# A change to a kernel

A Trainium2 kernel in raw Bass. Each change is traced through the code before it is run; then its result is given, and at the end why.

## The inputs

From the reference program:

~~~python
kernel_name = 'mk_dlrm_tower_d1_rec_r8_b3a1e7'
~~~

The reference program's inputs, by name, type and shape:

~~~text
dense_ctx: float32 [512, 16]
ids: int32 [512, 26]
tbl_0: float32 [12500, 32]
tbl_1: float32 [1250, 32]
tbl_2: float32 [1250, 32]
tbl_3: float32 [1000, 32]
tbl_4: float32 [12500, 32]
tbl_5: float32 [1000, 32]
tbl_6: float32 [1250, 32]
tbl_7: float32 [1250, 32]
tbl_8: float32 [1000, 32]
tbl_9: float32 [12500, 32]
tbl_10: float32 [1000, 32]
tbl_11: float32 [12500, 32]
tbl_12: float32 [125000, 32]
tbl_13: float32 [1000, 32]
tbl_14: float32 [12500, 32]
tbl_15: float32 [125000, 32]
tbl_16: float32 [12500, 32]
tbl_17: float32 [1000, 32]
tbl_18: float32 [1000, 32]
tbl_19: float32 [125000, 32]
tbl_20: float32 [125000, 32]
tbl_21: float32 [12500, 32]
tbl_22: float32 [1000, 32]
tbl_23: float32 [125000, 32]
tbl_24: float32 [125000, 32]
tbl_25: float32 [12500, 32]
W_top1: float32 [272, 512]
b_top1: float32 [512]
W_top2: float32 [512, 256]
b_top2: float32 [256]
W_top3: float32 [256, 1]
L0_rec_W1: float32 [128, 26, 26]
L0_rec_b1: float32 [128]
L0_rec_W2: float32 [128, 128, 26]
L0_rec_b2: float32 [128]
~~~

## The kernel

This version passes the check below.

~~~python
from contextlib import ExitStack
import concourse.bass as bass
from concourse import mybir
from concourse.alu_op_type import AluOpType as ALU
F32 = mybir.dt.float32
BF16 = mybir.dt.bfloat16
I32 = mybir.dt.int32
ACT = mybir.ActivationFunctionType
AX = mybir.AxisListType
P = 128
NF = 26
NH = NF // 2
K = 32
B = 512
G = B // P
NT = P // 4
PARTS = ((0, NH), (NH, NF - 2), (NF - 2, NF))
Q1 = (NH + 1) // 2
Q2 = NH - Q1
NIN = NH + Q1 * (Q1 - 1) // 2 + Q2 * (Q2 - 1) // 2
SGL = NIN
ONE = SGL + NH
HALF = 64
ACR = HALF
NX = Q1 * Q2
MC = ACR + NX
assert ONE + 2 == HALF
BLK = 4
NB = NT // BLK
XBLK = 8
TB = NB + NT // XBLK
LW = 2 * (HALF + NX)
L3_AT = 1
OH_AT = (4, 6)
WARM_CTX, WARM_VA = 9, 7
RING = 3
MIX = NX + NH * NH
PR = NIN + NX + NIN + 1
PR_ACROSS, PR_OWN, PR_ONE = NIN, NIN + NX, PR - 1
GR = NH * NF + NH * NH
GCH = (127, 128, 126, 126)
GC = len(GCH)
GOFF = tuple(sum(GCH[:i]) for i in range(GC))
assert sum(GCH) == GR and GOFF[2] <= NH * NF and GCH[2] == GCH[3]
H = 128
CTX = 16
SLOTS = P // CTX
CTX_SLOTS = ("hi", "mid", "lo", None, "hi", "mid", "hi", None)
D1, D2 = 512, 256
OH = (3, 5, 8, 10)
OH_G = 1
OCT = 8
OR = 1000 // OCT
M1, M2 = D1 // P, D2 // P
def inner_pairs():
    at, out = NH, []
    for q_first, q_end in ((0, Q1), (Q1, NH)):
        for p in range(q_first, q_end - 1):
            n = q_end - 1 - p
            out.append((at, p, p + 1, n))
            at += n
    assert at == NIN
    return out
def build(nc, a, y):
    with ExitStack() as ctx:
        def sb(name, shape, dt=F32):
            return ctx.enter_context(nc.sbuf_tensor(name, shape, dt))
        def sem(name):
            return ctx.enter_context(nc.semaphore(name))
        idx = sb("idx", [P, G, NF], I32)
        emb = sb("emb", [P, G, NF * K])
        l = sb("l", [P, NT, LW])
        R = sb("r", [P, NT, 4, NF])
        t_in = sb("t_in", [P, NF, P])
        t_ac = sb("t_ac", [P, NH, P])
        gram = sb("gram", [P, GC, P])
        ident = sb("ident", [P, P])
        w1 = sb("w1", [P, NF, NF])
        w2_room = sb("w2_room", [P, NF * PR])
        prod = w2_room[:, :].rearrange("p (j w) -> p j w", w=PR)
        w2t = sb("w2t", [P, NF, H])
        w1s = sb("w1s", [P, 2 * PR + MIX + NX])
        w1p = [w1s[:, 0:PR], w1s[:, PR + MIX + NX:]]
        w1x = [w1s[:, PR:PR + NX], w1s[:, PR + MIX:PR + MIX + NX]]
        w1ab = w1s[:, PR + NX:PR + MIX].rearrange("p (u v) -> p u v", v=NH)
        w1_of = [w1s[:, 0:PR + MIX], w1s[:, PR + NX:]]
        w1g = sb("w1g", [P, GR])
        mix = sb("mix", [P, NF, MIX])
        vh_in = sb("vh_in", [P, NF, P])
        vh_ac = sb("vh_ac", [P, NH, MC])
        v_in = sb("v_in", [P, NF, H])
        v_ac = sb("v_ac", [P, NH, H])
        wg = sb("wg", [P, GC, H])
        rows = sb("rows", [10, P])
        cols = sb("cols", [P, 10])
        kb = sb("kb", [P, 2])
        ctx_in = sb("ctx_in", [P, G, CTX])
        ctx_part = sb("ctx_part", [P, G, CTX], BF16)
        ctx_rest = [sb(f"ctx_rest{i}", [P, G, CTX]) for i in range(2)]
        ctx_x = sb("ctx_x", [P, G, SLOTS, CTX])
        ctx_t = sb("ctx_t", [P, G, P], BF16)
        wt1 = sb("wt1", [P, 2, D1])
        wt1c_in = sb("wt1c_in", [P, D1])
        wt1c_mid = sb("wt1c_mid", [P, D1], BF16)
        wt1c_rest = [sb("wt1c_rest", [P, D1]), wt1c_in]
        wt1c = sb("wt1c", [P, D1], BF16)
        wt2 = sb("wt2", [P, M1, D2])
        z = sb("z", [P, 2, P])
        h1 = sb("h1", [P, M1, P])
        h2 = sb("h2", [P, M2, P])
        yrow = sb("yrow", [1, B])
        octet = sb("octet", [P, len(OH), B - OH_G * P], I32)
        onehot = octet[:, :, :].bitcast(F32)
        small_tbl = sb("small_tbl", [P, len(OH), OCT * K])
        place_in = sb("place_in", [P, G - OH_G, len(OH)], I32)
        place = sb("place", [P, G - OH_G, len(OH)])
        mask = sb("mask", [P, G - OH_G, len(OH), OCT])
        iota_p = sb("iota_p", [P, 1], I32)
        iota_pf = sb("iota_pf", [P, 1])
        iota_a = sb("iota_a", [P, OCT], I32)
        iota_af = sb("iota_af", [P, OCT])
        masked = ctx_x[:, :, :, :].rearrange("p g s c -> p (g s c)").rearrange("p (f a d) -> p f a d", f=2, a=OCT)
        gram_dram = nc.dram_tensor("gram_scratch", [GR, P], F32, kind="Internal").ap()
        ring = [ctx.enter_context(nc.psum_tensor(f"ring{i}", [P, 512], F32)) for i in range(RING)]
        sg = [ctx.enter_context(nc.psum_tensor(f"sg_{x}", [P, 512], F32)) for x in "ab"]
        sgt = [bank[:, 0:NT * NH].rearrange("p (t f) -> p t f", f=NH) for bank in sg]
        zp = [None, ctx.enter_context(nc.psum_tensor("z2p", [P, 512], F32))[:, 0:P]]
        h1p = ctx.enter_context(nc.psum_tensor("h1p", [P, M1, P], F32))
        h2y = ctx.enter_context(nc.psum_tensor("h2y", [P, 4, P], F32))
        h2p, yp = [h2y[:, m, :] for m in range(M2)], h2y[0:1, M2, :]
        h2_tail, y_tail = [h1p[:, 0, :], h2p[1]], zp[1][0:1, :]
        ids_in = sem("ids_in")
        w2_in = sem("w2_in")
        w1_in = sem("w1_in")
        rows_in = sem("rows_in")
        ctx_loaded = sem("ctx_loaded")
        wt_in = sem("wt_in")
        wt1c_loaded = sem("wt1c_loaded")
        gathered = [[sem(f"gathered{g}_{c}") for c in range(3)] for g in range(G)]
        part_in = sem("part_in")
        ident_step = sem("ident_step")
        ctx_split = sem("ctx_split")
        wt1c_split = sem("wt1c_split")
        pre_done = sem("pre_done")
        pre_out = sem("pre_out")
        w1_ready = sem("w1_ready")
        vh_mixed = sem("vh_mixed")
        vh_ready = sem("vh_ready")
        zeroed = sem("zeroed")
        gap_zeroed = sem("gap_zeroed")
        singles = sem("singles")
        singles_out = sem("singles_out")
        r_ready = sem("r_ready")
        pairs = sem("pairs")
        t_done = sem("t_done")
        t_out = sem("t_out")
        gram_a_stored = sem("gram_a_stored")
        gram_b_stored = sem("gram_b_stored")
        gram_in = sem("gram_in")
        z2_done = sem("z2_done")
        z1_done = sem("z1_done")
        z1_ready = sem("z1_ready")
        z2_ready = sem("z2_ready")
        h1_done = sem("h1_done")
        h1_ready = sem("h1_ready")
        h2_done = sem("h2_done")
        h2_ready = sem("h2_ready")
        y_done = sem("y_done")
        y_ready = sem("y_ready")
        y_out = sem("y_out")
        octet_in = sem("octet_in")
        place_loaded = sem("place_loaded")
        small_in = sem("small_in")
        iota_ready = sem("iota_ready")
        octet_step = sem("octet_step")
        onehot_ready = sem("onehot_ready")
        picked = sem("picked")
        masked_ready = sem("masked_ready")
        picked_out = sem("picked_out")
        kb_ready = sem("kb_ready")
        def cut(count, most):
            return [(j, min(most, count - j)) for j in range(0, count, most)]
        pre = [("ctx", 0, 0), ("small", 0, 0)]
        pre += [("mix", x, 1) for x in range(NF)]
        pre += [("wg", 0, 0)]
        EARLY = len(pre)
        pre += [("v_ac", j, n) for j, n in cut(NH, 4)]
        LATE = len(pre)
        pre += [("v_in", j, n) for j, n in cut(NH, 4)]
        LATER = len(pre)
        pre += [("v_in", NH + j, n) for j, n in cut(NH, 4)]
        at = {b: n for n, b in enumerate(pre)}
        turns = [("pre", n) for n in range(EARLY)] + [("t", n) for n in range(TB)]
        def picks(g):
            return [("oh", (g - OH_G) * 2 + k) for k in range(2)] if OH_G <= g < G else []
        turns += [("pre", n) for n in range(EARLY, LATE)] + picks(1)
        turns += [("pre", n) for n in range(LATE, len(pre))] + [("z1", 0)]
        for g in range(1, G):
            for n in range(TB):
                turns += [("t", TB * g + n)]
                if n in OH_AT and picks(g + 1):
                    turns += [picks(g + 1)[OH_AT.index(n)]]
            turns += [("z1", g)]
        turn_of = {t: i for i, t in enumerate(turns)}
        def bank_of(kind, n):
            return ring[turn_of[kind, n] % RING]
        def bank_free(kind, n):
            i = turn_of[kind, n] - RING
            if i < 0:
                return None
            old, m = turns[i]
            return {"pre": pre_out, "t": t_out, "z1": z1_ready, "oh": picked_out}[old], m + 1
        h1_tail = [bank[:, 0:P] for bank in ring if bank is not bank_of("z1", G - 1)] + [bank[:, 0:P] for bank in sg]
        MIX_OUT = [at[("mix", NH - 1, 1)] + 1, at[("mix", NF - 1, 1)] + 1]
        def rows_of(g, f0, f1):
            return sum(not (g >= OH_G and f in OH) for f in range(f0, f1))
        def lc(c, col, n):
            o = c * HALF + col if col < HALF else 2 * HALF + c * NX + col - HALF
            return l[:, :, o:o + n]
        def vcol(c, js, col, n):
            if col < HALF:
                return vh_in[:, js, c * HALF + col:c * HALF + col + n]
            return vh_ac[:, js, c * HALF + col - HALF:c * HALF + col - HALF + n]
        block = ctx.enter_context(nc.Block())
        @block.sync
        def _(sp):
            sp.dma_start(idx[:, :, :], a["ids"].rearrange("(g p) f -> p g f", p=P)).then_inc(ids_in, 16)
            sp.dma_start(w2t[:, :, :], a["L0_rec_W2"]).then_inc(w2_in, 16)
            sp.dma_start(w1[:, :, :], a["L0_rec_W1"]).then_inc(w1_in, 16)
            sp.dma_start(wt1[:, :, :], a["W_top1"][0:2 * P, :].rearrange("(c p) n -> p c n", p=P)).then_inc(wt_in, 16)
            for s in range(SLOTS):
                sp.dma_start(wt1c_in[s * CTX:(s + 1) * CTX, :], a["W_top1"][2 * P:2 * P + CTX, :]).then_inc(wt1c_loaded, 16)
            sp.dma_start(wt2[:, :, :], a["W_top2"].rearrange("(c p) n -> p c n", p=P)).then_inc(wt_in, 16)
            sp.dma_start(octet[0:OR, :, :], a["octet_ids"]).then_inc(octet_in, 16)
            sp.dma_start(place_in[:, :, :], a["place_ids"]).then_inc(place_loaded, 16)
            for i, f in enumerate(OH):
                sp.dma_start(small_tbl[0:OR, i, :], a[f"tbl_{f}"].rearrange("(r a) d -> r (a d)", a=OCT)).then_inc(small_in, 16)
            for g in range(G):
                for c, (f0, f1) in enumerate(PARTS):
                    sp.wait_ge(gathered[g][c], 16 * rows_of(g, f0, f1))
                    sp.sem_inc(part_in, 1)
            sp.wait_ge(y_ready, G)
            sp.dma_start(y.rearrange("b o -> o b"), yrow[:, :]).then_inc(y_out, 16)
            sp.wait_ge(y_out, 16)
        @block.gpsimd
        def _(pool):
            pool.memset(ident[:, :], 0.0).then_inc(ident_step, 1)
            pool.wait_ge(ident_step, 1)
            pool.affine_select(out=ident[:, :], in_=ident[:, :], compare_op=ALU.not_equal, fill=1.0, base=0,
                               pattern=[[-1, P]], channel_multiplier=1).then_inc(ident_step, 1)
            pool.iota(iota_p[:, :], pattern=[[0, 1]], base=0, channel_multiplier=1).then_inc(iota_ready, 1)
            pool.iota(iota_a[:, :], pattern=[[1, OCT]], base=0, channel_multiplier=0).then_inc(iota_ready, 1)
            pool.wait_ge(ids_in, 16)
            for g in range(G):
                for f in range(NF):
                    if g >= OH_G and f in OH:
                        continue
                    part = [c for c, (f0, f1) in enumerate(PARTS) if f0 <= f < f1][0]
                    pool.indirect_dma_start(
                        out=emb[:, g, f * K:(f + 1) * K], out_offset=None, in_=a[f"tbl_{f}"][:, :],
                        in_offset=bass.IndirectOffsetOnAxis(ap=idx[:, g, f:f + 1], axis=0),
                    ).then_inc(gathered[g][part], 16)
        @block.vector
        def _(dve):
            dve.memset(ctx_x[:, :, :, :], 0.0).then_inc(ctx_split, 1)
            for c in range(2):
                dve.memset(lc(c, ONE, 1), 1.0)
                dve.memset(lc(c, ONE + 1, 1), 0.0)
                dve.memset(vh_in[:, c * NH:(c + 1) * NH, c * HALF:(c + 1) * HALF], 0.0)
                dve.memset(vh_in[:, (1 - c) * NH:(2 - c) * NH, c * HALF + SGL:(c + 1) * HALF], 0.0)
            dve.memset(vh_ac[:, :, NX:HALF], 0.0)
            dve.memset(t_ac[P // 4:HALF, :, :], 0.0).then_inc(gap_zeroed, 1)
            dve.wait_ge(ctx_loaded, 16)
            x = ctx_in
            for n, part in enumerate(("hi", "mid", "lo")):
                dve.tensor_copy(ctx_part[:, :, :], x[:, :, :]).then_inc(ctx_split, 1)
                dve.wait_ge(ctx_split, 2 * n + 2)
                for s in range(SLOTS):
                    if CTX_SLOTS[s] == part:
                        last = dve.tensor_copy(ctx_x[:, :, s, :], ctx_part[:, :, :])
                if n < 2:
                    last = dve.tensor_tensor(ctx_rest[n][:, :, :], x[:, :, :], ctx_part[:, :, :], ALU.subtract)
                    x = ctx_rest[n]
                last.then_inc(ctx_split, 1)
                dve.wait_ge(ctx_split, 2 * n + 3)
            dve.memset(R[:, 0:NT // 2, :, :], 0.0)
            dve.wait_ge(w1_in, 16)
            dve.tensor_tensor(w1ab, w1[:, 0:NH, NH:NF], w1[:, NH:NF, 0:NH].rearrange("p v u -> p u v"), ALU.add)
            for c in range(2):
                o = c * NH
                last = dve.tensor_tensor(w1x[c].rearrange("p (u v) -> p u v", v=Q2), w1[:, o:o + Q1, o + Q1:o + NH],
                                         w1[:, o + Q1:o + NH, o:o + Q1].rearrange("p v u -> p u v"), ALU.add)
            last.then_inc(w1_ready, 1)
            dve.wait_ge(w1_ready, 1)
            w1flat = w1[:, :, :].rearrange("p u v -> p (u v)")
            for c in range(2):
                o = c * NH
                d0 = o * (NF + 1)
                pairs_of = w1p[1 - c]
                dve.tensor_copy(pairs_of[:, 0:NH], w1flat[:, d0:d0 + (NH - 1) * (NF + 1) + 1:NF + 1])
                for col, p, q, n in inner_pairs():
                    dve.tensor_tensor(pairs_of[:, col:col + n], w1[:, o + p, o + q:o + q + n],
                                      w1[:, o + q:o + q + n, o + p], ALU.add)
                last = dve.tensor_copy(pairs_of[:, PR_ACROSS:PR_OWN], w1x[c])
            last.then_inc(w1_ready, 1)
            dve.wait_ge(w1_ready, 2)
            for d in range(2):
                last = dve.tensor_copy(w1p[d][:, PR_OWN:PR_ONE], w1p[1 - d][:, 0:NIN])
            last.then_inc(w1_ready, 1)
            wga = w1g[:, 0:NH * NF].rearrange("p (u v) -> p u v", v=NF)
            dve.tensor_copy(wga[:, :, 0:NH], w1[:, 0:NH, 0:NH])
            dve.tensor_copy(wga[:, :, NH:NF], w1ab)
            dve.tensor_copy(w1g[:, NH * NF:GR].rearrange("p (u v) -> p u v", v=NH), w1[:, NH:NF, NH:NF]).then_inc(w1_ready, 1)
            def mixed(c, x0, x1, quarters):
                first, n = (0, NH * NH) if not quarters else (NH * NH, NX)
                if c == 0:
                    first = NX - first if not quarters else 0
                v = mix[:, c * NH + x0:c * NH + x1, first:first + n]
                return v.rearrange("p x (u v) -> p x u v", v=NH if not quarters else Q2)
            def mixed_terms(c):
                dve.wait_ge(pre_out, MIX_OUT[c])
                def m(x, xn, u, un):
                    v = mixed(c, x, x + xn, False)
                    return v[:, :, u:u + un, :] if c == 0 else v[:, :, :, u:u + un].rearrange("p x j u -> p x u j")
                def sums(dst, x, xn, u, un):
                    return dve.tensor_tensor(dst, m(x, xn, u, un), m(u, un, x, xn).rearrange("p q x j -> p x q j"), ALU.add)
                js = slice((1 - c) * NH, (2 - c) * NH)
                for p in range(NH):
                    dve.tensor_copy(vcol(c, js, p, 1).rearrange("p j o -> p (j o)"), m(p, 1, p, 1).rearrange("p a b j -> p (a b j)"))
                for col, p, q, n in inner_pairs():
                    sums(vcol(c, js, col, n).rearrange("p j (x q) -> p x q j", x=1), p, 1, q, n)
                for p in range(Q1):
                    last = sums(vcol(c, slice(0, NH), ACR + p * Q2, Q2).rearrange("p j (x q) -> p x q j", x=1), p, 1, Q1, Q2)
                last.then_inc(vh_mixed, 1)
            def add_unmixed(c):
                dve.wait_ge(pre_out, MIX_OUT[1])
                dve.wait_ge(vh_mixed, c + 1)
                js, w = slice((1 - c) * NH, (2 - c) * NH), prod[:, (1 - c) * NH:(2 - c) * NH, :]
                v, x = vcol(c, js, 0, NIN), vcol(c, slice(0, NH), ACR, NX)
                if c == 0:
                    dve.tensor_copy(vcol(c, js, ONE, 1), w[:, :, PR_ONE:PR])
                dve.tensor_tensor(v, v, w[:, :, 0:NIN], ALU.add)
                dve.tensor_tensor(x, x, w[:, :, PR_ACROSS:PR_OWN], ALU.add).then_inc(vh_ready, 1)
            def own_terms(c):
                for quarter, (x0, x1) in enumerate(((0, Q1), (Q1, NH))):
                    js = slice(c * NH + Q1, c * NH + NH) if quarter == 0 else slice(c * NH, c * NH + Q1)
                    def m(x, xn, u, un):
                        v = mixed(c, x, x + xn, True)
                        u -= x0
                        return v[:, :, u:u + un, :] if quarter == 0 else v[:, :, :, u:u + un].rearrange("p x j u -> p x u j")
                    for p in range(x0, x1):
                        dve.tensor_copy(vcol(c, js, p, 1).rearrange("p j o -> p (j o)"), m(p, 1, p, 1).rearrange("p a b j -> p (a b j)"))
                    for col, p, q, n in inner_pairs():
                        if x0 <= p < x1:
                            last = dve.tensor_tensor(
                                vcol(c, js, col, n).rearrange("p j (x q) -> p x q j", x=1),
                                m(p, 1, q, n), m(q, n, p, 1).rearrange("p q x j -> p x q j"), ALU.add)
                last.then_inc(vh_mixed, 1)
                dve.wait_ge(vh_mixed, 3 + c)
                js, w = slice(c * NH, (c + 1) * NH), prod[:, c * NH:(c + 1) * NH, :]
                v = vcol(c, js, 0, NIN)
                if c == 0:
                    dve.tensor_copy(vcol(c, js, ONE, 1), w[:, :, PR_ONE:PR])
                dve.tensor_tensor(v, v, w[:, :, PR_OWN:PR_ONE], ALU.add).then_inc(vh_ready, 1)
            def one_hot():
                dve.wait_ge(iota_ready, 2)
                dve.wait_ge(octet_in, 16)
                dve.tensor_copy(iota_pf[:, :], iota_p[:, :])
                dve.tensor_copy(iota_af[:, :], iota_a[:, :])
                dve.tensor_scalar(octet[0:OR, :, :], octet[0:OR, :, :], 3, None, ALU.logical_shift_right).then_inc(octet_step, 1)
                dve.wait_ge(place_loaded, 16)
                dve.tensor_scalar(place_in[:, :, :], place_in[:, :, :], OCT - 1, None, ALU.bitwise_and).then_inc(octet_step, 1)
                dve.wait_ge(octet_step, 2)
                dve.tensor_scalar(onehot[0:OR, :, :], octet[0:OR, :, :], iota_pf[0:OR, 0:1], None, ALU.is_equal).then_inc(onehot_ready, 1)
                dve.tensor_copy(place[:, :, :], place_in[:, :, :]).then_inc(octet_step, 1)
                dve.wait_ge(octet_step, 3)
                n = (G - OH_G) * len(OH)
                dve.tensor_tensor(mask[:, :, :, :].rearrange("p g f a -> p (g f) a"),
                                  place[:, :, :].rearrange("p g f -> p (g f)").unsqueeze(2).to_broadcast([P, n, OCT]),
                                  iota_af[:, :].unsqueeze(1).to_broadcast([P, n, OCT]), ALU.is_equal).then_inc(octet_step, 1)
                dve.wait_ge(octet_step, 4)
            def pick(g):
                for kind, n in picks(g):
                    k = n % 2
                    dve.wait_ge(picked, n + 1)
                    src = bank_of("oh", n)[:, :].rearrange("p (f a d) -> p f a d", f=2, a=OCT)
                    pair = mask[:, g - OH_G, 2 * k:2 * k + 2, :].unsqueeze(3).to_broadcast([P, 2, OCT, K])
                    if n > 0:
                        dve.wait_ge(picked_out, n)
                    dve.tensor_tensor(masked, src, pair, ALU.mult).then_inc(masked_ready, 1)
                    dve.wait_ge(masked_ready, n + 1)
                    f0, f1 = OH[2 * k], OH[2 * k + 1]
                    dst = emb[:, g, :].rearrange("p (f d) -> p f d", d=K)[:, f0:f1 + 1:f1 - f0, :]
                    dve.tensor_reduce(dst, masked.rearrange("p f a d -> p f d a"), AX.X, ALU.add).then_inc(picked_out, 1)
            def take_part(g, part):
                f0, f1 = PARTS[part]
                c = f0 // NH
                o = f0 - c * NH
                w = f1 - f0
                dve.wait_ge(part_in, 3 * g + part + 1)
                if part == 0 and picks(g):
                    dve.wait_ge(picked_out, picks(g)[-1][1] + 1)
                dve.transpose(sgt[c][:, :, o:o + w].rearrange("p t f -> p f t"),
                              emb[:, g, f0 * K:f1 * K]).then_inc(singles, 1)
                if g > 0 and part < 2:
                    dve.wait_ge(t_done, TB * g)
                dve.wait_ge(singles, 3 * g + part + 1)
                dve.tensor_copy(lc(c, SGL + o, w), sgt[c][:, :, o:o + w]).then_inc(singles_out, 1)
                if g > 0 and part == 0:
                    dve.wait_ge(t_done, TB * g)
                for q in range(4):
                    s = slice(K * q, K * (q + 1))
                    last = dve.tensor_copy(R[s, :, q, f0:f1], sgt[c][s, :, o:o + w])
                last.then_inc(r_ready, 1)
            def squares(c):
                return dve.tensor_tensor(lc(c, 0, NH), sgt[c], lc(c, SGL, NH), ALU.mult)
            def products(c, runs):
                for col, p, q, n in runs:
                    last = dve.tensor_tensor(lc(c, col, n), sgt[c][:, :, q:q + n],
                                             lc(c, SGL + p, 1).to_broadcast([P, NT, n]), ALU.mult)
                return last
            inner = inner_pairs()
            across = [(ACR + p * Q2, p, Q1, Q2) for p in range(Q1)]
            def build_a(g):
                take_part(g, 0)
                dve.wait_ge(singles_out, 3 * g + 1)
                squares(0)
                products(0, inner + across).then_inc(pairs, 2)
            def build_b(g):
                take_part(g, 1)
                take_part(g, 2)
                dve.wait_ge(singles_out, 3 * g + 3)
                squares(1)
                products(1, inner).then_inc(pairs, 1)
                products(1, across).then_inc(pairs, 1)
            def split_wt1c():
                mid, lo = slice(P // 2, 3 * P // 4), slice(3 * P // 4, P)
                low = slice(P // 2, P)
                dve.wait_ge(wt1c_loaded, 16 * SLOTS)
                dve.tensor_copy(wt1c[:, :], wt1c_in[:, :]).then_inc(wt1c_split, 1)
                dve.wait_ge(wt1c_split, 1)
                dve.tensor_tensor(wt1c_rest[0][low, :], wt1c_in[low, :], wt1c[low, :], ALU.subtract).then_inc(wt1c_split, 1)
                dve.wait_ge(wt1c_split, 2)
                dve.tensor_copy(wt1c[mid, :], wt1c_rest[0][mid, :])
                dve.tensor_copy(wt1c_mid[lo, :], wt1c_rest[0][lo, :]).then_inc(wt1c_split, 1)
                dve.wait_ge(wt1c_split, 3)
                dve.tensor_tensor(wt1c_rest[1][lo, :], wt1c_rest[0][lo, :], wt1c_mid[lo, :], ALU.subtract).then_inc(wt1c_split, 1)
                dve.wait_ge(wt1c_split, 4)
                dve.tensor_copy(wt1c[lo, :], wt1c_rest[1][lo, :]).then_inc(wt1c_split, 1)
            dve.memset(R[:, NT // 2:NT, :, :], 0.0).then_inc(zeroed, 1)
            split_wt1c()
            dve.wait_ge(zeroed, 1)
            one_hot()
            build_a(0)
            mixed_terms(0)
            add_unmixed(0)
            build_b(0)
            mixed_terms(1)
            add_unmixed(1)
            own_terms(0)
            own_terms(1)
            pick(1)
            for g in range(1, G):
                build_a(g)
                build_b(g)
                pick(g + 1)
        @block.tensor
        def _(pe):
            def keep_warm(count):
                for _ in range(count):
                    pe.matmul(h1p[:, 0, :], ident[:, :], ident[:, :], start=True, stop=True)
            def prepare(n):
                kind, c, m = pre[n]
                ps = bank_of("pre", n)
                if bank_free("pre", n):
                    pe.wait_ge(*bank_free("pre", n))
                if kind == "small":
                    pe.wait_ge(rows_in, 16 * 5)
                    last = pe.transpose(ps[:, 0:10], rows[:, :], ident[0:10, 0:10])
                elif kind == "ctx":
                    keep_warm(WARM_CTX)
                    pe.wait_ge(ctx_split, 7)
                    for g in range(G):
                        last = pe.transpose(ps[:, g * P:(g + 1) * P], ctx_x[:, g, :, :].rearrange("p s c -> p (s c)"), ident[:, :])
                elif kind == "mix":
                    if c == 0:
                        pe.wait_ge(w1_ready, 3)
                        pe.wait_ge(pre_out, at[("small", 0, 0)] + 1)
                        pe.wait_ge(w2_in, 16)
                    last = pe.matmul(ps[:, 0:PR + MIX], w2t[:, c, :], w1_of[c // NH], start=True, stop=True)
                elif kind == "wg":
                    pe.wait_ge(w1_ready, 4)
                    for i in range(GC):
                        w = GCH[i]
                        last = pe.transpose(ps[0:w, i * H:(i + 1) * H], w1g[:, GOFF[i]:GOFF[i] + w], ident[:, :])
                else:
                    if kind == "v_ac":
                        pe.wait_ge(vh_ready, 2)
                    else:
                        pe.wait_ge(vh_ready, 3 if c < NH else 4)
                    v = {"v_ac": vh_ac, "v_in": vh_in}[kind]
                    for i in range(m):
                        last = pe.transpose(ps[0:v.shape[2], i * H:(i + 1) * H], v[:, c + i, :], ident[:, :])
                last.then_inc(pre_done, 1)
            def t_block(g, n, first):
                if n == 0:
                    pe.wait_ge(pairs, 4 * g + 3)
                    pe.wait_ge(r_ready, 3 * (g + 1))
                elif n == NB:
                    pe.wait_ge(pairs, 4 * (g + 1))
                pe.wait_ge(*bank_free("t", TB * g + n))
                ps = bank_of("t", TB * g + n)
                if n < NB:
                    for i in range(BLK):
                        t = n * BLK + i
                        last = pe.matmul(ps[:, i * 4 * NF:(i + 1) * 4 * NF], l[:, t, 0:P],
                                         R[:, t, :, :].rearrange("p q f -> p (q f)"), start=True, stop=True)
                else:
                    for i in range(XBLK):
                        t = (n - NB) * XBLK + i
                        s = slice(i * 4 * NH, (i + 1) * 4 * NH)
                        pe.matmul(ps[0:NX, s], l[:, t, P:P + NX], R[:, t, :, NH:NF], start=True, stop=True)
                        last = pe.matmul(ps[HALF:HALF + NX, s], l[:, t, P + NX:LW], R[:, t, :, 0:NH], start=True, stop=True)
                last.then_inc(t_done, 1)
            def look_up(g, ks=(0, 1)):
                for kind, n in [p for p in picks(g) if p[1] % 2 in ks]:
                    if n == 0:
                        pe.wait_ge(onehot_ready, 1)
                        pe.wait_ge(small_in, 16 * len(OH))
                    pe.wait_ge(*bank_free("oh", n))
                    ps = bank_of("oh", n)
                    for i in range(2):
                        f = 2 * (n % 2) + i
                        last = pe.matmul(ps[:, i * OCT * K:(i + 1) * OCT * K], onehot[0:OR, f, (g - OH_G) * P:(g - OH_G + 1) * P],
                                         small_tbl[0:OR, f, :], start=True, stop=True)
                    last.then_inc(picked, 1)
            def gram_part(g):
                pe.wait_ge(gram_in, 48 * (g + 1))
                pe.wait_ge(*bank_free("z1", g))
                for i in range(GC):
                    w = GCH[i]
                    last = pe.matmul(bank_of("z1", g)[:, 0:P], wg[0:w, i, :], gram[0:w, i, :], start=(i == 0), stop=(i == GC - 1))
                last.then_inc(z1_done, 1)
            def z_group(g, first, tail=False):
                def inner(j0, j1, start=False, stop=False):
                    for j in range(j0, j1):
                        last = pe.matmul(zp[1], v_in[:, j, :], t_in[:, j, :], start=(start and j == j0), stop=(stop and j == j1 - 1))
                    return last
                def across(start=False, stop=False):
                    for j in range(NH):
                        last = pe.matmul(zp[1], v_ac[0:MC, j, :], t_ac[0:MC, j, :], start=(start and j == 0), stop=(stop and j == NH - 1))
                    return last
                if first:
                    pe.wait_ge(t_out, TB * (g + 1))
                    pe.wait_ge(pre_out, LATE)
                    across(start=True)
                    for n in range(LATE, LATER):
                        prepare(n)
                    pe.wait_ge(pre_out, LATER)
                    inner(0, NH)
                    for n in range(LATER, len(pre)):
                        prepare(n)
                    gram_part(g)
                    pe.wait_ge(pre_out, len(pre))
                    inner(NH, NF, stop=True).then_inc(z2_done, 1)
                    return
                pe.wait_ge(t_out, TB * g + NB)
                inner(0, NF, start=True)
                pe.wait_ge(t_out, TB * (g + 1))
                if not tail:
                    across(stop=True).then_inc(z2_done, 1)
                    gram_part(g)
                    return
                across(stop=True).then_inc(z2_done, 1)
                gram_part(g)
                pe.wait_ge(z2_ready, g + 1)
                for m in range(M1):
                    pe.matmul(h1_tail[m], wt1c[:, m * P:(m + 1) * P], ctx_t[:, g, :], start=True, stop=False)
                    pe.matmul(h1_tail[m], wt1[:, 1, m * P:(m + 1) * P], z[:, 1, :], start=False, stop=False)
                pe.wait_ge(z1_ready, g + 1)
                for m in range(M1):
                    pe.matmul(h1_tail[m], wt1[:, 0, m * P:(m + 1) * P], z[:, 0, :],
                              start=False, stop=True).then_inc(h1_done, 1)
            def layer1(g):
                pe.wait_ge(z1_ready, g + 1)
                pe.wait_ge(z2_ready, g + 1)
                for m in range(M1):
                    s = slice(m * P, (m + 1) * P)
                    pe.matmul(h1p[:, m, :], wt1c[:, s], ctx_t[:, g, :], start=True, stop=False)
                    pe.matmul(h1p[:, m, :], wt1[:, 0, s], z[:, 0, :], start=False, stop=False)
                    last = pe.matmul(h1p[:, m, :], wt1[:, 1, s], z[:, 1, :], start=False, stop=True)
                last.then_inc(h1_done, 1)
            def layer2(g, out, tail=False):
                for m in range(M2):
                    for kc in range(M1):
                        if m == 0:
                            pe.wait_ge(h1_ready, M1 * g + kc + 1)
                        last = pe.matmul(out[m], wt2[:, kc, m * P:(m + 1) * P], h1[:, kc, :],
                                         start=(kc == 0), stop=(kc == M1 - 1))
                    if tail or m == M2 - 1:
                        last.then_inc(h2_done, 1)
            def layer3(g, out, tail=False):
                if not tail:
                    pe.wait_ge(h2_ready, M2 * (g + 1))
                for kc in range(M2):
                    if tail:
                        pe.wait_ge(h2_ready, M2 * g + kc + 1)
                    last = pe.matmul(out, cols[:, 6 + kc:7 + kc], h2[:, kc, :], start=(kc == 0), stop=(kc == M2 - 1))
                last.then_inc(y_done, 1)
            pe.wait_ge(ident_step, 2)
            for n in range(EARLY):
                prepare(n)
            for n in range(TB):
                t_block(0, n, True)
            for n in range(EARLY, LATE):
                prepare(n)
            look_up(1)
            z_group(0, True)
            pe.wait_ge(wt_in, 32)
            pe.wait_ge(wt1c_split, 5)
            for g in range(1, G - 1):
                layer1(g - 1)
                layer2(g - 1, h2p)
                for n in range(TB):
                    t_block(g, n, False)
                    if n == L3_AT:
                        layer3(g - 1, yp)
                    if n in OH_AT:
                        look_up(g + 1, (OH_AT.index(n),))
                z_group(g, False)
            layer1(G - 2)
            layer2(G - 2, h2p)
            for n in range(TB):
                t_block(G - 1, n, False)
                if n == L3_AT:
                    layer3(G - 2, yp)
            z_group(G - 1, False, tail=True)
            pe.wait_ge(y_ready, G - 1)
            layer2(G - 1, h2_tail, tail=True)
            layer3(G - 1, y_tail, tail=True)
        @block.scalar
        def _(act):
            act.dma_start(ctx_in[:, :, :], a["dense_ctx"].rearrange("(g p) c -> p g c", p=P)).then_inc(ctx_loaded, 16)
            act.dma_start(rows[0:4, :], a["b_top1"].rearrange("(r n) -> r n", n=P)).then_inc(rows_in, 16)
            act.dma_start(rows[4:6, :], a["b_top2"].rearrange("(r n) -> r n", n=P)).then_inc(rows_in, 16)
            act.dma_start(rows[6:8, :], a["W_top3"].rearrange("(r n) o -> r (n o)", n=P)).then_inc(rows_in, 16)
            act.dma_start(rows[8:9, :], a["L0_rec_b1"].rearrange("(r n) -> r n", n=P)).then_inc(rows_in, 16)
            act.dma_start(rows[9:10, :], a["L0_rec_b2"].rearrange("(r n) -> r n", n=P)).then_inc(rows_in, 16)
            def take_out(n):
                kind, c, m = pre[n]
                ps = bank_of("pre", n)
                act.wait_ge(pre_done, n + 1)
                if kind == "small":
                    for d in range(2):
                        act.copy(w1p[d][:, PR_ONE:PR], ps[:, 8:9])
                    last = act.copy(cols[:, :], ps[:, 0:10])
                elif kind == "ctx":
                    for g in range(G):
                        last = act.copy(ctx_t[:, g, :].rearrange("p (t q) -> p t q", q=4),
                                        ps[:, g * P:(g + 1) * P].rearrange("p (q t) -> p t q", q=4))
                elif kind == "mix":
                    unmixed, mixed = (0, PR) if c < NH else (MIX, 0)
                    act.copy(prod[:, c, :], ps[:, unmixed:unmixed + PR])
                    last = act.copy(mix[:, c, :], ps[:, mixed:mixed + MIX])
                elif kind == "wg":
                    for i in range(GC):
                        last = act.copy(wg[0:GCH[i], i, :], ps[0:GCH[i], i * H:(i + 1) * H])
                else:
                    r, dst = (MC, v_ac) if kind == "v_ac" else (P, v_in)
                    dst = dst[0:r, c:c + m, :]
                    last = act.copy(dst.rearrange("p j h -> p (j h)"), ps[0:r, 0:m * H])
                last.then_inc(pre_out, 1)
            for n in range(EARLY):
                take_out(n)
            act.mul(kb[:, :], cols[:, 8:10], float(K)).then_inc(kb_ready, 1)
            act.wait_ge(kb_ready, 1)
            def copy_block(g, n):
                act.wait_ge(t_done, TB * g + n + 1)
                ps = bank_of("t", TB * g + n)
                if n < NB:
                    act.copy(t_in[:, :, n * 4 * BLK:(n + 1) * 4 * BLK],
                             ps[:, 0:BLK * 4 * NF].rearrange("p (x j) -> p j x", j=NF)).then_inc(t_out, 1)
                else:
                    if g == 0 and n == NB:
                        act.wait_ge(gap_zeroed, 1)
                    src = ps[:, 0:XBLK * 4 * NH].rearrange("p (x j) -> p j x", j=NH)
                    s = slice((n - NB) * 4 * XBLK, (n - NB + 1) * 4 * XBLK)
                    act.copy(t_ac[0:NX, :, s], src[0:NX, :, :])
                    act.copy(t_ac[HALF:HALF + NX, :, s], src[HALF:HALF + NX, :, :]).then_inc(t_out, 1)
            def gram_out(g):
                act.wait_ge(t_out, TB * g + NB)
                act.dma_start(gram_dram[0:NH * NF, :].rearrange("(u v) b -> u v b", v=NF),
                              t_in[SGL:SGL + NH, :, :]).then_inc(gram_a_stored, 16)
                act.dma_start(gram_dram[NH * NF:GR, :].rearrange("(u v) b -> u v b", v=NH),
                              t_in[HALF + SGL:HALF + SGL + NH, NH:NF, :]).then_inc(gram_b_stored, 16)
            def gram_turn(g):
                act.wait_ge(gram_a_stored, 16 * (g + 1))
                for i in range(2):
                    act.dma_start(gram[0:GCH[i], i, :], gram_dram[GOFF[i]:GOFF[i] + GCH[i], :]).then_inc(gram_in, 16)
                act.wait_ge(gram_b_stored, 16 * (g + 1))
                act.dma_start(gram[0:GCH[2], 2:GC, :],
                              gram_dram[GOFF[2]:GR, :].rearrange("(c p) b -> p c b", c=2)).then_inc(gram_in, 16)
            def z_copy(g, order):
                done, ready = (z1_done, z2_done), (z1_ready, z2_ready)
                for i in order:
                    act.wait_ge(done[i], g + 1)
                    src = zp[1] if i else bank_of("z1", g)[:, 0:P]
                    act.activation(z[:, i, :], src, ACT.Identity, bias=kb[:, i:i + 1]).then_inc(ready[i], 1)
            def relu1(g):
                act.wait_ge(h1_done, g + 1)
                for m in range(M1):
                    act.activation(h1[:, m, :], h1p[:, m, :], ACT.Relu, bias=cols[:, m:m + 1]).then_inc(h1_ready, 1)
            def relu2(g):
                act.wait_ge(h2_done, g + 1)
                for m in range(M2):
                    act.activation(h2[:, m, :], h2p[m], ACT.Relu, bias=cols[:, 4 + m:5 + m]).then_inc(h2_ready, 1)
            def y_copy(g, src):
                act.wait_ge(y_done, g + 1)
                yg = yrow[:, g * P:(g + 1) * P]
                act.copy(yg.rearrange("o (q t) -> o t q", q=4), src.rearrange("o (t q) -> o t q", q=4)).then_inc(y_ready, 1)
            for n in range(TB):
                copy_block(0, n)
                if n == NB:
                    gram_out(0)
            for n in range(EARLY, LATE):
                take_out(n)
            gram_turn(0)
            for n in range(LATE, len(pre)):
                take_out(n)
            z_copy(0, (0, 1))
            def group(g):
                relu1(g - 1)
                relu2(g - 1)
                for n in range(TB):
                    copy_block(g, n)
                    if n == NB:
                        gram_out(g)
                    if n == L3_AT:
                        y_copy(g - 1, yp)
                gram_turn(g)
            for g in range(1, G - 1):
                group(g)
                z_copy(g, (1, 0))
            group(G - 1)
            z_copy(G - 1, (1, 0))
            for m in range(M1):
                act.wait_ge(h1_done, G - 1 + m + 1)
                act.activation(h1[:, m, :], h1_tail[m], ACT.Relu, bias=cols[:, m:m + 1]).then_inc(h1_ready, 1)
            for m in range(M2):
                act.wait_ge(h2_done, G - 1 + m + 1)
                act.activation(h2[:, m, :], h2_tail[m], ACT.Relu, bias=cols[:, 4 + m:5 + m]).then_inc(h2_ready, 1)
            y_copy(G - 1, y_tail)
_INS = (["dense_ctx", "ids"] + [f"tbl_{f}" for f in range(NF)]
        + ["W_top1", "b_top1", "W_top2", "b_top2", "W_top3", "L0_rec_W1", "L0_rec_b1", "L0_rec_W2", "L0_rec_b2", "octet_ids", "place_ids"])
def kernel(**inputs):
    import numpy as _np
    import concourse.bacc as _bacc
    from concourse import mybir as _mybir
    from concourse.bass_utils import run_bass_kernel_spmd as _run
    inputs = dict(inputs)
    by_field = _np.transpose(_np.asarray(inputs["ids"])[OH_G * P:, list(OH)])
    inputs["octet_ids"] = _np.broadcast_to(by_field, (OR,) + by_field.shape)
    inputs["place_ids"] = _np.transpose(by_field.reshape(len(OH), G - OH_G, P), (2, 1, 0))
    nc = _bacc.Bacc("TRN2", target_bir_lowering=False, num_devices=1)
    arrays, args = {}, {}
    for name in _INS:
        x = inputs[name] if name != "L0_rec_W2" else _np.transpose(_np.asarray(inputs[name]), (1, 2, 0))
        x = _np.ascontiguousarray(x)
        arrays[f"in_{name}"] = x
        args[name] = nc.dram_tensor(f"in_{name}", x.shape, _mybir.dt.from_np(x.dtype), kind="ExternalInput").ap()
    y = nc.dram_tensor("out_y", (B, 1), _mybir.dt.float32, kind="ExternalOutput").ap()
    build(nc, args, y)
    r = _run(nc, [arrays], core_ids=[0])
    return r.results[0]["out_y"]
~~~

## The check

Each version is built for the chip and then run in the instruction-level simulator with its race detector on. The run must end, and the outputs must be finite and agree with the reference within bounds. A version can fail by a data race, a semaphore race, a deadlock, NaN or inf, wrong values, a read of memory that it has not written, or a refusal by the build. The simulator fills memory that was never written with NaN and refuses most reads of bytes that still belong to an earlier tile. The race detector takes semaphore waits and drains, with what follows from them, as order. Queue order serves between TensorE's matmuls and transposes, except in the row-tile case below; on another engine it does not order a compute instruction's write after an earlier compute instruction's read, whatever the distance. It also counts as data races, when nothing orders them, two engines on one PSUM bank and 32-partition quadrant, reads included; two matmuls from different row tiles of one tiling mode into one bank and quadrant; and two Pool instructions in which different Q7 cores both read or both write the same 16 partitions, the cores being counted from each operand's start partition. A wait on an engine's compute instruction covers its earlier compute instructions. Most reads of SBUF or PSUM bytes last written under another tensor's name are refused, padding included.

## Change 1, to the kernel above

~~~diff
--- before.py
+++ after.py
@@ -402,11 +402,17 @@
                     dve.wait_ge(picked_out, picks(g)[-1][1] + 1)
                 dve.transpose(sgt[c][:, :, o:o + w].rearrange("p t f -> p f t"),
                               emb[:, g, f0 * K:f1 * K]).then_inc(singles, 1)
-                if g > 0 and part < 2:
-                    dve.wait_ge(t_done, TB * g)
+                if g > 0 and part == 0:
+                    dve.wait_ge(t_done, TB * (g - 1) + NB)
                 dve.wait_ge(singles, 3 * g + part + 1)
                 dve.tensor_copy(lc(c, SGL + o, w), sgt[c][:, :, o:o + w]).then_inc(singles_out, 1)
-                if g > 0 and part == 0:
+            def fill_r(g, part):
+                if g == 0:
+                    return
+                f0, f1 = PARTS[part]
+                c = f0 // NH
+                o, w = f0 - c * NH, f1 - f0
+                if part == 0:
                     dve.wait_ge(t_done, TB * g)
                 for q in range(4):
                     s = slice(K * q, K * (q + 1))
@@ -425,13 +431,17 @@
                 take_part(g, 0)
                 dve.wait_ge(singles_out, 3 * g + 1)
                 squares(0)
-                products(0, inner + across).then_inc(pairs, 2)
+                products(0, inner).then_inc(pairs, 1)
+                fill_r(g, 0)
+                products(0, across).then_inc(pairs, 1)
             def build_b(g):
                 take_part(g, 1)
+                fill_r(g, 1)
                 take_part(g, 2)
                 dve.wait_ge(singles_out, 3 * g + 3)
                 squares(1)
                 products(1, inner).then_inc(pairs, 1)
+                fill_r(g, 2)
                 products(1, across).then_inc(pairs, 1)
             def split_wt1c():
                 mid, lo = slice(P // 2, 3 * P // 4), slice(3 * P // 4, P)
@@ -449,7 +459,6 @@
                 dve.tensor_copy(wt1c[lo, :], wt1c_rest[1][lo, :]).then_inc(wt1c_split, 1)
             dve.memset(R[:, NT // 2:NT, :, :], 0.0).then_inc(zeroed, 1)
             split_wt1c()
-            dve.wait_ge(zeroed, 1)
             one_hot()
             build_a(0)
             mixed_terms(0)
@@ -513,8 +522,10 @@
                 if n < NB:
                     for i in range(BLK):
                         t = n * BLK + i
-                        last = pe.matmul(ps[:, i * 4 * NF:(i + 1) * 4 * NF], l[:, t, 0:P],
-                                         R[:, t, :, :].rearrange("p q f -> p (q f)"), start=True, stop=True)
+                        fields = R[:, t, :, :].rearrange("p q f -> p (q f)")
+                        s = slice(i * 4 * NF, (i + 1) * 4 * NF)
+                        pe.matmul(ps[0:HALF, s], l[:, t, 0:HALF], fields, start=True, stop=True)
+                        last = pe.matmul(ps[HALF:P, s], l[:, t, HALF:P], fields, start=True, stop=True)
                 else:
                     for i in range(XBLK):
                         t = (n - NB) * XBLK + i
@@ -670,9 +681,21 @@
                     dst = dst[0:r, c:c + m, :]
                     last = act.copy(dst.rearrange("p j h -> p (j h)"), ps[0:r, 0:m * H])
                 last.then_inc(pre_out, 1)
+            def fill_r(part):
+                f0, f1 = PARTS[part]
+                c = f0 // NH
+                o, w = f0 - c * NH, f1 - f0
+                act.wait_ge(zeroed, 1)
+                act.wait_ge(singles_out, part + 1)
+                for q in range(4):
+                    s = slice(K * q, K * (q + 1))
+                    last = act.copy(R[s, :, q, f0:f1], lc(c, SGL + o, w)[s, :, :])
+                last.then_inc(r_ready, 1)
             for n in range(EARLY):
                 take_out(n)
             act.mul(kb[:, :], cols[:, 8:10], float(K)).then_inc(kb_ready, 1)
+            for part in range(len(PARTS)):
+                fill_r(part)
             act.wait_ge(kb_ready, 1)
             def copy_block(g, n):
                 act.wait_ge(t_done, TB * g + n + 1)
~~~

### Trace

1. The diff, hunk by hunk.
   - DVE `take_part`: the wait before the write of `lc(c, SGL + o, w)` becomes `t_done >= TB*(g-1)+NB`, for part 0 only. The R copies move into a new `fill_r(g, part)`, which returns at once for g = 0 and waits `t_done >= TB*g` for part 0.
   - DVE `build_a`/`build_b`: `pairs` goes up 1 + 1 instead of 2, with `fill_r` calls interleaved.
   - DVE: `dve.wait_ge(zeroed, 1)` is removed.
   - PE `t_block`: one 128-column matmul becomes two of 64 columns, into `ps[0:HALF, s]` and `ps[HALF:P, s]`.
   - ACT: `fill_r(part)` for group 0 reads `l`, writes `R`, increments `r_ready`, and waits `zeroed` and `singles_out`.

2. Constants. NH=13, Q1=7, Q2=6, NIN=13+21+15=49=SGL, ONE=62, HALF=64, NX=42, MC=106. NT=32, NB=8, TB=12. `lc(0, ...)` covers l columns 0..63 plus 128..169. `lc(1, ...)` covers 64..127 plus 170..211. The columns below HALF stay inside `l[:, t, 0:P]`.

3. Can the DVE overwrite l while the PE still reads it? For g=1, part 0 waits `t_done >= 8`, so blocks n=0..7 of group 0 are finished. Those alone read `l[:, t, 0:P]`. Blocks 8..11 read `l[:, t, P:P + NX]` and `l[:, t, P + NX:LW]`, columns 128 and up. After the wait the DVE writes columns 49..61, `squares(0)` writes 0..12 and `products(0, inner)` writes 13..48, all disjoint from 128 and up. `products(0, across)` writes 128..169, but follows `fill_r(1, 0)`, which waits `t_done >= 12`. Group 3 waits 32, then 36, with the same meaning. Part 1 has no wait of its own, but the DVE has passed `t_done >= TB*g` in `fill_r(g, 0)` before `build_b`. Every l write in group g is ordered.

4. Is R overwritten early for g >= 1? `fill_r(g, 0)` waits `t_done >= TB*g` and parts 1 and 2 follow it on the DVE. All R readers of the earlier group are counted there. Closed.

5. Group 0 on ACT: who wrote the bytes it touches? `act.copy(R[s, :, q, f0:f1], lc(c, SGL + o, w)[s, :, :])` reads l columns written by `dve.tensor_copy(lc(c, SGL + o, w), ...).then_inc(singles_out, 1)`. The wait `singles_out >= part + 1` matches parts 0, 1, 2 in DVE order. The R destination was cleared by two DVE memsets. The second carries `.then_inc(zeroed, 1)`, and a wait on it covers the earlier `R[:, 0:NT // 2, :, :]` memset too. The slices are 32 partitions at 0, 32, 64 and 96 on both sides, fp32 in SBUF, with three dims, legal for ACT. Source and previous source (`sgt`) hold equal values, since l got a plain fp32 copy of `sgt`.

6. Does ACT's read of l race with a later DVE write? While ACT reads columns 49..61, the DVE writes 0..48 and 128..169, other bytes. The same columns are written next in group 1, after `t_done >= 8`. The PE could increment `t_done` only after `r_ready >= 3`, and only ACT supplies those three, each after its four copies. For c=1, columns 113..123 are written by part 1 and 124..125 by part 2; the split read of parts 1 and 2 matches. The chain ACT, PE, DVE orders it.

7. Is `r_ready` now a semaphore race, with two incrementing engines? The PE waits 3 in group 0. The DVE's first increment comes in `fill_r(1, 0)`, after `t_done >= 12`, which follows the PE's passing of the wait for 3. Thus only ACT's increments can meet 3, and they precede all the DVE's. The waits for 6, 9 and 12 need the DVE's three per group; group g+1's come after `t_done >= TB*(g+1)`, again past the preceding wait. No ambiguity.

8. `pairs`: the PE waits `4 * g + 3` at n=0. Increments per group are a-inner, a-across, b-inner, b-across. Value 3 covers both inner sets and the first across; 4(g+1) at n=NB covers the last. `fill_r(g, 2)` comes after increment 3, but the PE separately waits `r_ready >= 3*(g+1)`, so R is whole before block 0. Closed.

9. Deadlock? ACT's three `fill_r` calls stand after its EARLY take-outs and before `copy_block`. To reach `singles_out` = 3 the DVE passes `mixed_terms(0)` and `add_unmixed(0)`, which need `pre_out` at MIX_OUT[0] and MIX_OUT[1], both inside EARLY. `build_b(0)` needs `part_in`, fed by gathers. `one_hot` needs Pool and DMA only. The PE's EARLY work needs `w1_ready` and `ctx_split`, supplied before `build_a(0)`. Nothing the DVE needs before `singles_out` = 3 comes from ACT after `fill_r`. `kb_ready` is waited later but was already incremented. In later groups, `t_done >= TB*(g-1)+NB` is weaker than the old wait. No cycle.

10. The removed `zeroed` wait. It also ordered DVE work with itself. `one_hot` touches `octet`, `place_in`, `place`, `mask` and the iota buffers, none written by the earlier memsets or by `split_wt1c`. It ends with `dve.wait_ge(octet_step, 4)`, incremented by a DVE instruction later than the memset, which covers all earlier ones before `build_a(0)`. DVE writes to R in group 1 are ordered behind the memset and behind ACT's copies through `t_done`. The PE's first R read is behind `r_ready` 3, hence behind `zeroed`. Nothing is lost.

11. DVE reads of `sgt` before later transposes into it; queue order does not serve for this. `sgt[0]`: its last reads in group g are now `fill_r(g, 0)` and `products(0, across)`. Before group g+1's part 0 transpose the DVE waits `singles >= 3g+2`, incremented by the part 1 transpose issued after those reads. `sgt[1]`: the last reads are `fill_r(g, 2)` and `products(1, across)`; the wait `singles >= 3(g+1)+1` on the next part 0 transpose covers them before the part 1 transpose. Within a group, part 2 writes fields 11..12 while `fill_r(g, 1)` reads 0..10, disjoint words, and the same engine uses the bank.

12. The sg banks serve `h1_tail`. The PE writes them after `z2_ready >= G`, which is after `pairs >= 16`, incremented by `products(1, across)` behind the last `fill_r`. ACT's new copies touch only SBUF, so they add no bank conflict.

13. RAW on the DVE: `squares(0)` keeps `singles_out >= 3g+1`; the b side keeps `3g+3`. `fill_r` reads sgt after `singles >= 3g+part+1` in `take_part`.

14. The split matmuls. Both have K=128, so a single row tile, and M=64 with outputs starting at partitions 0 and 64: column tiles 0 and 64. The Trainium skill's PSUM page says different column tiles may use one bank on disjoint partitions, and forbids only different row tiles. Its zero region is bank by written quadrants: quadrants 0 and 1, then 2 and 3. Each slice is one start/stop product and accumulates nothing, so cleared bits do no harm. The widest slice ends at 416 of 512 columns. Together the halves write all 128 partitions with the former values.

15. Does ACT's read of `ps[:, ...]` cover the first half matmul? `last.then_inc(t_done, 1)` is on the second half of i=3; the skill's TensorE page says matmuls complete in program order, and the wait covers earlier ones. Closed.

16. Names: `lc`, `PARTS`, `zeroed` and `singles_out` are visible in the ACT block, and `fill_r` on the DVE defines f0, f1, c, o and w itself. No buffer grows.

17. Weighing: no fault follows from any step. The riskiest access is the early DVE write of l columns 49..61 while across blocks still run, closed by `l[:, t, P:P + NX]` reading other columns. Next is the shared `r_ready`, closed by `dve.wait_ge(t_done, TB * g)`. The forecast is that the version passes.

Verdict before the run: it passes the check (chance of passing: 91 in 100).

### Result

The version passed the check.

## Why change 1 passed

A near version failed with a data race:

~~~text
PsumBankConflict: PSUM bank conflict (core 0): Activation READ(sg_a) and the earlier DVE READ(sg_a) both use PSUM bank 3, partitions 0-31, and nothing orders them: the earlier instruction is DVE instruction #92 and engine Activation is only synchronized with DVE instructions through #72.
Prior Instruction I-501 : DVE TensorTensor out=[dt.float32@l_set+164:[[6784, 128], [212, 32], [1, 6]]] in=[dt.float32@sg_a_set+7:[[512, 128], [13, 32], [1, 6]], dt.float32@l_set+55:[[6784, 128], [212, 32], [0, 6]]] op=AluOpType.mult  update:S[pairs]++1
[cut]
~~~

From that version to this one:

~~~diff
--- before.py
+++ after.py
@@ -401,6 +401,4 @@
                 if part == 0 and picks(g):
                     dve.wait_ge(picked_out, picks(g)[-1][1] + 1)
-                if g == 1 and part == 0:
-                    dve.wait_ge(r_ready, 3)
                 dve.transpose(sgt[c][:, :, o:o + w].rearrange("p t f -> p f t"),
                               emb[:, g, f0 * K:f1 * K]).then_inc(singles, 1)
@@ -689,8 +687,8 @@
                 o, w = f0 - c * NH, f1 - f0
                 act.wait_ge(zeroed, 1)
-                act.wait_ge(singles, part + 1)
+                act.wait_ge(singles_out, part + 1)
                 for q in range(4):
                     s = slice(K * q, K * (q + 1))
-                    last = act.copy(R[s, :, q, f0:f1], sgt[c][s, :, o:o + w])
+                    last = act.copy(R[s, :, q, f0:f1], lc(c, SGL + o, w)[s, :, :])
                 last.then_inc(r_ready, 1)
             for n in range(EARLY):
~~~

The place most likely to break is the group 0 fill of R, which moves to the Scalar engine while the Vector engine keeps working on the sg banks. In the near version it was `act.copy(R[s, :, q, f0:f1], sgt[c][s, :, o:o + w])` behind a wait on `singles`. The message names its read of sg_a and DVE #92, a multiply reading sg_a from column 7, count 6, with output at l column 164. That is 128 + 6*6, the p = 6 run of `products(0, across)`. The Scalar engine was ordered only through DVE #72.

The deciding rule is stated by the check and by the Trainium skill's PSUM page: two engines on one bank and 32-partition quadrant collide, reads included. The near version's `dve.wait_ge(r_ready, 3)` came only at g == 1, too late for the group 0 products.

Here the source is `lc(c, SGL + o, w)[s, :, :]` in SBUF, behind `act.wait_ge(singles_out, part + 1)`. The `singles_out` increment sits on the copy that writes those columns. The products write other l columns, and group 1 rewrites these only after `t_done >= 8`, which needs `r_ready >= 3`. In the kernel before the change the Vector engine made the R copies itself, so no second engine touched the sg banks before they served as `h1_tail`.

On a chip. No chip run of this version is shown, and a pass in the simulator leaves that open.

The trace in hindsight. The forecast was right. Steps 5 and 12 decided it: ACT's group 0 copy reads `lc(c, SGL + o, w)` in SBUF, so ACT first meets the sg banks as `h1_tail`, behind `pairs >= 16`. Step 6 closes the hazard on l that replaces the bank conflict. Recounted: LW = 212, across columns 128..169 and 170..211, first waits of `t_done` 8 then 12, and a widest slice ending at 416. The pass settles, for the simulator, the shared `r_ready`, the removed `zeroed` wait and the split into two column tiles. No step rested on a left-out line.

To carry over. When a copy out of PSUM moves to another engine, list every access the first engine still makes to that bank, reads included. If it reads an SBUF copy instead, check that its wait covers the instruction that writes the copy and that the next overwrite is ordered behind the read.
